# A change to a kernel

A Trainium2 kernel in Tile for eight cores. Each change is traced through the code before it is run; then its result is given, and at the end why.

## The inputs

From the reference program:

~~~python
kernel_name = 'mk_xattn_ffn_d1_seqx_r8_694b48'
~~~

The reference program's inputs, by name, type and shape, before any split over the cores:

~~~text
x: bfloat16 [8, 256, 128]
ctx_2048: bfloat16 [8, 512, 256]
L0_xattn_w_qkv: bfloat16 [384, 128]
L0_xattn_w_proj: bfloat16 [128, 128]
L0_xattn_b_proj: bfloat16 [128]
L0_ffn_conf_w: bfloat16 [8, 128]
L0_ffn_conf_b: bfloat16 [8]
L0_ffn_gate_w: bfloat16 [8, 512, 128]
L0_ffn_up_w: bfloat16 [8, 512, 128]
L0_ffn_down_w: bfloat16 [8, 128, 512]
L0_ffn_wealth: bfloat16 [8]
~~~

## The kernel

This version passes the check below.

~~~python
from concourse import bass, mybir
from concourse.masks import make_identity
F32 = mybir.dt.float32
BF = mybir.dt.bfloat16
ACT = mybir.ActivationFunctionType
ALU = mybir.AluOpType
AX = mybir.AxisListType
ENG = mybir.EngineType
SAFE = 60.0
GROUPS = [list(range(8))]
def input_shard_spec():
    d = ("core_a", "core_b", "hbm")
    return {
        "x": (d, None, None),
        "ctx_2048": (d, None, None),
        "L0_ffn_gate_w": (d, None, None),
        "L0_ffn_up_w": (d, None, None),
        "L0_ffn_down_w": (d, None, None),
    }
def kernel(tc, ins, outs):
    nc = tc.nc
    out = outs[0]
    x, ctx = ins["x"], ins["ctx_2048"]
    NI = 2
    with (
        tc.sbuf_pool(name="const", bufs=1) as cp,
        tc.sbuf_pool(name="work", bufs=3) as wp,
        tc.sbuf_pool(name="pexp", bufs=12) as pp,
        tc.psum_pool(name="psS", bufs=3) as psS,
        tc.psum_pool(name="psA", bufs=2) as psA,
    ):
        x_sb = cp.tile([128, 2, 128], BF, name="x_sb")
        wq_sb = cp.tile([128, 3, 128], BF, name="wq_sb")
        ctx_sb = cp.tile([128, 4, 256], BF, name="ctx_sb")
        nc.sync.dma_start(out=x_sb[:, 0, :], in_=x[0, 0:128, :])
        nc.sync.dma_start(out=wq_sb[:], in_=ins["L0_xattn_w_qkv"][:, :].rearrange("(t p) c -> p t c", p=128))
        nc.sync.dma_start(out=ctx_sb[:], in_=ctx[0].rearrange("(t p) c -> p t c", p=128))
        nc.sync.dma_start(out=x_sb[:, 1, :], in_=x[0, 128:256, :])
        gw_sb = cp.tile([128, 4, 128], BF, name="gw_sb")
        uw_sb = cp.tile([128, 4, 128], BF, name="uw_sb")
        dw_sb = cp.tile([128, 512], BF, name="dw_sb")
        nc.sync.dma_start(out=gw_sb[:], in_=ins["L0_ffn_gate_w"][0].rearrange("(t p) c -> p t c", p=128))
        nc.sync.dma_start(out=uw_sb[:], in_=ins["L0_ffn_up_w"][0].rearrange("(t p) c -> p t c", p=128))
        nc.sync.dma_start(out=dw_sb[:], in_=ins["L0_ffn_down_w"][0])
        wp_sb = cp.tile([128, 128], BF, name="wp_sb")
        nc.sync.dma_start(out=wp_sb[:], in_=ins["L0_xattn_w_proj"][:, :])
        cw_sb = cp.tile([8, 128], BF, name="cw_sb")
        nc.sync.dma_start(out=cw_sb[:], in_=ins["L0_ffn_conf_w"][:, :])
        bp_sb = cp.tile([128, 128], BF, name="bp_sb")
        nc.sync.dma_start(out=bp_sb[:], in_=ins["L0_xattn_b_proj"][:].partition_broadcast(128))
        cb_sb = cp.tile([128, 8], BF, name="cb_sb")
        nc.sync.dma_start(out=cb_sb[:], in_=ins["L0_ffn_conf_b"][:].partition_broadcast(128))
        we_sb = cp.tile([128, 8], BF, name="we_sb")
        nc.sync.dma_start(out=we_sb[:], in_=ins["L0_ffn_wealth"][:].partition_broadcast(128))
        with tc.manual_schedule(engines={ENG.PE, ENG.Activation, ENG.DVE, ENG.Pool}):
            ident = cp.tile([128, 128], BF, name="ident")
            maskf = cp.tile([128, 16, 128], BF, name="maskf")
            msk = cp.tile([128, 16], BF, name="msk")
            warm = cp.tile([128, 512], BF, name="warm")
            epst = cp.tile([128, 1], F32, name="epst")
            neghalf = cp.tile([128, 1], F32, name="neghalf")
            vx = cp.tile([128, 6, 16, 9], BF, name="vx")
            iota8 = cp.tile([128, 8], F32, name="iota8")
            nc.vector.memset(warm[:], 0.0)
            nc.vector.memset(epst[:], 1e-5)
            nc.gpsimd.memset(msk[:], 1.0)
            nc.gpsimd.affine_select(out=msk[:], in_=msk[:], pattern=[[-8, 16]], base=0, channel_multiplier=1, compare_op=ALU.is_ge, fill=0.0)
            nc.gpsimd.affine_select(out=msk[:], in_=msk[:], pattern=[[8, 16]], base=7, channel_multiplier=-1, compare_op=ALU.is_ge, fill=0.0)
            def mask_piece(i):
                nc.vector.tensor_copy(out=maskf[:, i * 4:i * 4 + 4, :], in_=msk[:, i * 4:i * 4 + 4].unsqueeze(2).to_broadcast([128, 4, 128]))
            make_identity(nc, ident[:])
            nc.gpsimd.memset(neghalf[:], -0.5)
            nc.gpsimd.memset(vx[:, :, :, 8:9], 1.0)
            nc.gpsimd.iota(iota8[:], pattern=[[1, 8]], base=0, channel_multiplier=0, allow_small_or_imprecise_dtypes=True)
            def ln_stats(src, tag, act=False, mid=()):
                mid = list(mid)
                st = wp.tile([128, 6], F32, name="st", tag="st" + tag)
                mv = wp.tile([128, 2], F32, name="mv", tag="mv" + tag)
                rs = wp.tile([128, 1], F32, name="rs", tag="rs" + tag)
                nc.vector.bn_stats(out=st[:], in_=src)
                if mid:
                    mid.pop(0)()
                nc.vector.bn_aggr(out=mv[:], in_=st[:])
                if act:
                    nc.scalar.activation(out=rs[:], in_=mv[:, 1:2], func=ACT.Sqrt, bias=epst[:])
                    if mid:
                        mid.pop(0)()
                    nc.vector.reciprocal(out=rs[:], in_=rs[:])
                else:
                    nc.vector.tensor_scalar(out=mv[:, 1:2], in0=mv[:, 1:2], scalar1=1e-5, scalar2=None, op0=ALU.add)
                    nc.gpsimd.tensor_tensor(out=rs[:], in0=mv[:, 1:2], in1=neghalf[:], op=ALU.pow)
                    if mid:
                        mid.pop(0)()
                return mv, rs
            def ln_apply(src, dst, mv, rs):
                nc.vector.tensor_scalar(out=dst, in0=src, scalar1=mv[:, 0:1], scalar2=rs[:], op0=ALU.subtract, op1=ALU.mult)
            xn = cp.tile([128, 2, 128], BF, name="xn")
            wqT = cp.tile([128, 3, 128], BF, name="wqT")
            kT = cp.tile([128, 768], BF, name="kT")
            xnT = cp.tile([128, 256], BF, name="xnT")
            qT = cp.tile([128, 256], BF, name="qT")
            qblk = cp.tile([128, 2, 16, 128], BF, name="qblk")
            def warm_up(n):
                ps = psS.tile([128, 2, 512], F32, name="wps", tag="s")
                for i in range(n):
                    nc.tensor.matmul(ps[:, 0, :], warm[:, 0:128], warm[:], start=True, stop=True)
            def xn_transpose(t):
                ps = psA.tile([128, 128], BF, name="pst", tag="a")
                nc.tensor.transpose(ps[:], xn[:, t, :], ident[:])
                nc.vector.tensor_copy(out=xnT[:, t * 128:(t + 1) * 128], in_=ps[:])
            def q_proj(t):
                qk = psA.tile([128, 128], F32, name="qk", tag="a")
                nc.tensor.matmul(qk[:], wqT[:, 0, :], xnT[:, t * 128:(t + 1) * 128], start=True, stop=True)
                nc.vector.tensor_copy(out=qT[:, t * 128:(t + 1) * 128], in_=qk[:])
            def q_block(t, hq, eng):
                eng.tensor_tensor(
                    out=qblk[:, t, hq * 4:hq * 4 + 4, :],
                    in0=qT[:, t * 128:(t + 1) * 128].unsqueeze(1).to_broadcast([128, 4, 128]),
                    in1=maskf[:, hq * 4:hq * 4 + 4, :], op=ALU.mult)
            NOP = lambda: None
            warm_up(6)
            mask_piece(0)
            mask_piece(1)
            mv0, rs0 = ln_stats(x_sb[:, 0, :], "a", True, mid=[NOP, lambda: mask_piece(2)])
            nc.scalar.preload_act_table_set("exp_and_others")
            ln_apply(x_sb[:, 0, :], xn[:, 0, :], mv0, rs0)
            ps = psS.tile([128, 3, 128], BF, name="pst", tag="s")
            for t in range(3):
                nc.tensor.transpose(ps[:, t, :], wq_sb[:, t, :], ident[:])
            nc.vector.tensor_copy(out=wqT[:, 0, :], in_=ps[:, 0, :])
            mask_piece(3)
            xn_transpose(0)
            mv1, rs1 = ln_stats(x_sb[:, 1, :], "a", False)
            psk = psS.tile([128, 4, 128], BF, name="pst", tag="s")
            for t in range(4):
                nc.tensor.transpose(psk[:, t, :], ctx_sb[:, t, 0:128], ident[:])
            nc.scalar.copy(out=kT[:, 0:512], in_=psk[:].rearrange("p a b -> p (a b)"))
            nc.scalar.copy(out=wqT[:, 1:3, :], in_=ps[:, 1:3, :])
            q_proj(0)
            nc.gpsimd.tensor_copy(out=vx[:, 0:4, :, 0:8], in_=ctx_sb[:, :, 128:256].rearrange("p t (h d) -> p t h d", d=8))
            SC = 8 ** -0.5
            x1 = cp.tile([128, 2, 128], F32, name="x1")
            x2 = cp.tile([128, 2, 128], BF, name="x2")
            x2T = cp.tile([128, 256], BF, name="x2T")
            comb = cp.tile([128, 2, 8], F32, name="comb")
            xb = cp.tile([128, 2, 128], F32, name="xb")
            ob = cp.tile([128, 2, 128], BF, name="ob")
            wT = cp.tile([128, 12, 128], BF, name="wT")
            wall = cp.tile([128, 8, 12, 128], BF, name="wall")
            wpT = cp.tile([128, 128], BF, name="wpT")
            cwT = cp.tile([128, 8], BF, name="cwT")
            def s_unit(t, j, mid=None, split=False):
                sp = psS.tile([128, 2, 512], F32, name="sp", tag="s")
                pe = pp.tile([128, 2, 4, 128], BF, name="pe", tag="pe")
                for b in range(2):
                    u = 2 * j + b
                    kt, hq = u // 4, u % 4
                    if mid:
                        mid(hq)
                    nc.tensor.matmul(sp[:, b, :], kT[:, kt * 128:(kt + 1) * 128],
                                     qblk[:, t, hq * 4:hq * 4 + 4, :].rearrange("p a b -> p (a b)"), start=True, stop=True)
                    if split:
                        nc.scalar.activation(out=pe[:, b].rearrange("p b c -> p (b c)"), in_=sp[:, b], func=ACT.Exp, scale=SC)
                if not split:
                    nc.scalar.activation(out=pe[:].rearrange("p a b c -> p a (b c)"), in_=sp[:], func=ACT.Exp, scale=SC)
                return pe
            def pv_unit(o, pe, j):
                for b in range(2):
                    u = 2 * j + b
                    kt, hq = u // 4, u % 4
                    for hh in range(4):
                        h = hq * 4 + hh
                        nc.tensor.matmul(o[:, h, :], pe[:, b, hh, :], vx[:, kt, h, :],
                                         start=(u == 0 and hh == 0), stop=(kt == 5), skip_group_check=True)
            def self_x():
                xn_transpose(1)
            def self_kq():
                qk = psA.tile([128, 2, 256], F32, name="qk", tag="a")
                nc.tensor.matmul(qk[:, 0, :], wqT[:, 1, :], xnT[:], start=True, stop=True)
                nc.tensor.matmul(qk[:, 1, 0:128], wqT[:, 0, :], xnT[:, 128:256], start=True, stop=True)
                nc.vector.tensor_copy(out=kT[:, 512:768], in_=qk[:, 0, :])
                nc.vector.tensor_copy(out=qT[:, 128:256], in_=qk[:, 1, 0:128])
            def self_v():
                vs = psA.tile([128, 2, 128], F32, name="vs", tag="a")
                for t in range(2):
                    nc.tensor.matmul(vs[:, t, :], xnT[:, t * 128:(t + 1) * 128], wqT[:, 2, :], start=True, stop=True)
                nc.vector.tensor_copy(out=vx[:, 4:6, :, 0:8], in_=vs[:].rearrange("p t (h d) -> p t h d", d=8))
            def wtrans(j):
                srcw = (gw_sb, uw_sb, dw_sb)[j]
                ps = psA.tile([128, 4, 128], BF, name="pst", tag="a")
                for t in range(4):
                    s = srcw[:, t, :] if j < 2 else srcw[:, t * 128:(t + 1) * 128]
                    nc.tensor.transpose(ps[:, t, :], s, ident[:])
                nc.vector.tensor_copy(out=wT[:, j * 4:j * 4 + 4, :], in_=ps[:])
            def wgather():
                with tc.collective(replica_groups=GROUPS, shared_outs=[wall[:]], sems=1) as cc:
                    cc.remote_dma_broadcast_einops(
                        wall[:].rearrange("p r a b -> p r (a b)"), wT[:].rearrange("p a b -> p (a b)"), remote_sem=cc.sems[0], repeat="R p f -> S p R f")
                    cc.wait_inc(cc.sems[0], 16, acquire=[wall[:]])
            def small_trans():
                ps = psA.tile([128, 2, 128], BF, name="pst", tag="a")
                nc.tensor.transpose(ps[:, 0, :], wp_sb[:], ident[:])
                nc.tensor.transpose(ps[:, 1, 0:8], cw_sb[:], ident[0:8, 0:8])
                nc.vector.tensor_copy(out=wpT[:], in_=ps[:, 0, :])
                nc.vector.tensor_copy(out=cwT[:], in_=ps[:, 1, 0:8])
                for t in range(2):
                    nc.gpsimd.tensor_tensor(out=xb[:, t, :], in0=x_sb[:, t, :], in1=bp_sb[:], op=ALU.add)
            def chain(t, o):
                S = {}
                def c0():
                    rd = wp.tile([128, 16], F32, name="rd")
                    nc.vector.reciprocal(out=rd[:], in_=o[:, :, 8])
                    a = wp.tile([128, 16, 8], BF, name="a")
                    nc.vector.tensor_tensor(out=a[:], in0=o[:, :, 0:8], in1=rd[:].unsqueeze(2).to_broadcast([128, 16, 8]), op=ALU.mult)
                    ps = psA.tile([128, 128], BF, name="pst", tag="a")
                    nc.tensor.transpose(ps[:], a[:].rearrange("p h d -> p (h d)"), ident[:])
                    S["aT"] = aT = wp.tile([128, 128], BF, name="aT")
                    nc.vector.tensor_copy(out=aT[:], in_=ps[:])
                def c1():
                    pj = psA.tile([128, 128], F32, name="pj", tag="a")
                    nc.tensor.matmul(pj[:], aT_fb[:, t * 128:(t + 1) * 128], wpT[:], start=True, stop=False)
                    nc.tensor.matmul(pj[:], S["aT"][:], wpT[:], start=False, stop=True)
                    nc.vector.tensor_tensor(out=x1[:, t, :], in0=pj[:], in1=xb[:, t, :], op=ALU.add)
                    mv, rs = ln_stats(x1[:, t, :], "b")
                    ln_apply(x1[:, t, :], x2[:, t, :], mv, rs)
                def c2():
                    ps = psA.tile([128, 128], BF, name="pst", tag="a")
                    nc.tensor.transpose(ps[:], x2[:, t, :], ident[:])
                    nc.vector.tensor_copy(out=x2T[:, t * 128:(t + 1) * 128], in_=ps[:])
                def c3():
                    lg = psA.tile([128, 8], F32, name="lg", tag="a")
                    nc.tensor.matmul(lg[:], x2T[:, t * 128:(t + 1) * 128], cwT[:], start=True, stop=True)
                    S["z"] = z = wp.tile([128, 8], F32, name="z")
                    nc.vector.tensor_tensor(out=z[:], in0=lg[:], in1=cb_sb[:], op=ALU.add)
                    nc.scalar.activation(out=z[:], in_=z[:], func=ACT.Tanh, scale=0.5)
                def c4():
                    z = S["z"]
                    nc.vector.tensor_scalar(out=z[:], in0=z[:], scalar1=0.5, scalar2=0.5, op0=ALU.mult, op1=ALU.add)
                    nc.vector.tensor_tensor(out=z[:], in0=z[:], in1=we_sb[:], op=ALU.mult)
                    m8 = wp.tile([128, 8], F32, name="m8")
                    i8 = wp.tile([128, 8], mybir.dt.uint32, name="i8")
                    nc.vector.max_with_indices(m8[:], i8[:], z[:])
                    S["idf"] = idf = wp.tile([128, 2], F32, name="idf")
                    nc.vector.tensor_copy(out=idf[:], in_=i8[:, 0:2])
                    S["dl"] = dl = wp.tile([128, 2], F32, name="dl")
                    nc.vector.tensor_tensor(out=dl[:, 0:1], in0=m8[:, 0:1], in1=m8[:, 1:2], op=ALU.subtract)
                    nc.vector.tensor_tensor(out=dl[:, 1:2], in0=m8[:, 1:2], in1=m8[:, 0:1], op=ALU.subtract)
                    nc.scalar.activation(out=dl[:], in_=dl[:], func=ACT.Tanh, scale=0.5)
                def c5():
                    dl, idf = S["dl"], S["idf"]
                    w12 = wp.tile([128, 2], F32, name="w12")
                    nc.vector.tensor_scalar(out=w12[:], in0=dl[:], scalar1=0.5, scalar2=0.5, op0=ALU.mult, op1=ALU.add)
                    c0_ = wp.tile([128, 8], F32, name="c0")
                    nc.vector.tensor_scalar(out=c0_[:], in0=iota8[:], scalar1=idf[:, 0:1], scalar2=w12[:, 0:1], op0=ALU.is_equal, op1=ALU.mult)
                    c1_ = wp.tile([128, 8], F32, name="c1")
                    nc.vector.tensor_scalar(out=c1_[:], in0=iota8[:], scalar1=idf[:, 1:2], scalar2=w12[:, 1:2], op0=ALU.is_equal, op1=ALU.mult)
                    nc.vector.tensor_tensor(out=comb[:, t, :], in0=c0_[:], in1=c1_[:], op=ALU.add)
                return [c0, c1, c2, c3, c4, c5]
            def f_gu(t, e):
                gu = psS.tile([128, 2, 4, 128], F32, name="gu", tag="s")
                for half in range(2):
                    for c in range(4):
                        nc.tensor.matmul(gu[:, half, c, :], wall[:, e, half * 4 + c, :], x2T[:, t * 128:(t + 1) * 128], start=True, stop=True)
                return gu
            def f_act(gu, tanh):
                sil = wp.tile([128, 4, 128], BF, name="sil")
                hh = wp.tile([128, 4, 128], BF, name="hh")
                if tanh:
                    nc.scalar.activation(out=sil[:], in_=gu[:, 0], func=ACT.Tanh, scale=0.5)
                    th = wp.tile([128, 4, 128], BF, name="th")
                    nc.vector.scalar_tensor_tensor(out=th[:], in0=sil[:], scalar=1.0, in1=gu[:, 0], op0=ALU.add, op1=ALU.mult)
                    nc.vector.scalar_tensor_tensor(out=hh[:], in0=gu[:, 1], scalar=0.5, in1=th[:], op0=ALU.mult, op1=ALU.mult)
                else:
                    nc.scalar.activation(out=sil[:], in_=gu[:, 0], func=ACT.Silu)
                    nc.vector.tensor_tensor(out=hh[:], in0=gu[:, 1], in1=sil[:], op=ALU.mult)
                return hh
            def f_down(t, e, hh):
                dn = psA.tile([128, 128], F32, name="dn", tag="a")
                for c in range(4):
                    nc.tensor.matmul(dn[:], hh[:, c, :], wall[:, e, 8 + c, :], start=(c == 0), stop=(c == 3))
                if e < 6:
                    sc = wp.tile([128, 128], F32, name="sc")
                    if e % 2 == 0 or e < NI:
                        nc.scalar.activation(out=sc[:], in_=dn[:], func=ACT.Copy, scale=comb[:, t, e:e + 1])
                    else:
                        nc.vector.tensor_scalar(out=sc[:], in0=dn[:], scalar1=comb[:, t, e:e + 1], scalar2=None, op0=ALU.mult)
                    nc.gpsimd.tensor_tensor(out=x1[:, t, :], in0=sc[:], in1=x1[:, t, :], op=ALU.add)
                else:
                    nc.vector.scalar_tensor_tensor(
                        out=(x1 if e < 7 else ob)[:, t, :], in0=dn[:], scalar=comb[:, t, e:e + 1], in1=x1[:, t, :], op0=ALU.mult, op1=ALU.add)
            every = cp.tile([128, 2, 8, 128], BF, name="every")
            def send(t):
                with tc.collective(replica_groups=GROUPS, shared_outs=[every[:, t]], sems=1) as cc:
                    cc.remote_dma_broadcast_einops(every[:, t], ob[:, t, :], remote_sem=cc.sems[0], repeat="R p f -> S p R f")
                    cc.wait_inc(cc.sems[0], 16, acquire=[every[:, t]])
                nc.sync.dma_start(out=out[:, t * 128:(t + 1) * 128, :].rearrange("b p c -> p b c"), in_=every[:, t])
            sq = cp.tile([128, 1024], BF, name="sq")
            nmax = cp.tile([16, 4], F32, name="nmax")
            okt = cp.tile([16, 2], BF, name="okt")
            flag = cp.tile([1, 1], mybir.dt.int32, name="flag")
            af = cp.tile([128, 2, 16, 8], BF, name="af")
            aT_fb = cp.tile([128, 256], BF, name="aT_fb")
            def sq_ctx():
                nc.vector.tensor_tensor(out=sq[:, 0:512], in0=kT[:, 0:512], in1=kT[:, 0:512], op=ALU.mult)
            def sq_self():
                nc.gpsimd.memset(okt[:, 1:2], 1.0)
                nc.gpsimd.memset(aT_fb[:], 0.0)
                nc.vector.tensor_tensor(out=sq[:, 512:768], in0=kT[:, 512:768], in1=kT[:, 512:768], op=ALU.mult)
                nc.vector.tensor_tensor(out=sq[:, 768:1024], in0=qT[:], in1=qT[:], op=ALU.mult)
            def norm_ctx():
                pn = psA.tile([16, 512], F32, name="pn", tag="a")
                nc.tensor.matmul(pn[:], msk[:], sq[:, 0:512], start=True, stop=True)
                nc.vector.tensor_reduce(out=nmax[:, 0:1], in_=pn[:], axis=AX.X, op=ALU.max)
            def norm_self():
                pn = psA.tile([16, 2, 256], F32, name="pn", tag="a")
                nc.tensor.matmul(pn[:].rearrange("p a b -> p (a b)"), msk[:], sq[:, 512:1024], start=True, stop=True)
                nc.vector.tensor_reduce(out=nmax[:, 1:3], in_=pn[:], axis=AX.X, op=ALU.max)
                nc.vector.tensor_tensor(out=nmax[:, 3:4], in0=nmax[:, 0:1], in1=nmax[:, 1:2], op=ALU.max)
                nc.vector.tensor_tensor(out=nmax[:, 3:4], in0=nmax[:, 3:4], in1=nmax[:, 2:3], op=ALU.mult)
                nc.vector.tensor_scalar(out=okt[:, 0:1], in0=nmax[:, 3:4], scalar1=8.0 * SAFE * SAFE, scalar2=None, op0=ALU.is_le)
            def norm_flag():
                pf = psA.tile([1, 1], F32, name="pf", tag="a")
                nc.tensor.matmul(pf[:], okt[:, 0:1], okt[:, 1:2], start=True, stop=True)
                nc.vector.tensor_scalar(out=flag[:], in0=pf[:], scalar1=15.5, scalar2=None, op0=ALU.is_lt)
            def true_max_attention(done):
                with tc.For_i(0, 16) as h:
                    for t in range(2):
                        sp = psS.tile([128, 2, 512], F32, name="sp", tag="s")
                        sf = sp[:].rearrange("p a b -> p (a b)")
                        ql = qblk[:, t, bass.ds(h, 1), :].rearrange("p a b -> p (a b)")
                        nc.tensor.matmul(sf[:, 0:512], ql, kT[:, 0:512], start=True, stop=True)
                        nc.tensor.matmul(sf[:, 512:768], ql, kT[:, 512:768], start=True, stop=True)
                        nm = wp.tile([128, 1], F32, name="nm")
                        nc.vector.tensor_reduce(out=nm[:], in_=sf[:, 0:768], axis=AX.X, op=ALU.max)
                        nc.vector.tensor_scalar(out=nm[:], in0=nm[:], scalar1=-SC, scalar2=None, op0=ALU.mult)
                        pq = wp.tile([128, 768], BF, name="pq")
                        nc.scalar.activation(out=pq[:], in_=sf[:, 0:768], func=ACT.Exp, scale=SC, bias=nm[:])
                        pt = psS.tile([128, 6, 128], BF, name="pt", tag="s")
                        for kt in range(6):
                            nc.tensor.transpose(pt[:, kt, :], pq[:, kt * 128:(kt + 1) * 128], ident[:])
                        pT = wp.tile([128, 6, 128], BF, name="pT")
                        nc.vector.tensor_copy(out=pT[:], in_=pt[:])
                        of = psS.tile([128, 9], F32, name="of", tag="s")
                        for kt in range(6):
                            nc.tensor.matmul(of[:], pT[:, kt, :], vx[:, kt, bass.ds(h, 1), :].rearrange("p a b -> p (a b)"), start=(kt == 0), stop=(kt == 5))
                        rf = wp.tile([128, 1], F32, name="rf")
                        nc.vector.reciprocal(out=rf[:], in_=of[:, 8:9])
                        nc.vector.tensor_scalar(out=af[:, t, bass.ds(h, 1), :].rearrange("p a b -> p (a b)"), in0=of[:, 0:8], scalar1=rf[:], scalar2=None, op0=ALU.mult)
                for t in range(2):
                    pt = psS.tile([128, 128], BF, name="pt", tag="s")
                    nc.tensor.transpose(pt[:], af[:, t].rearrange("p h d -> p (h d)"), ident[:])
                    nc.vector.tensor_copy(out=aT_fb[:, t * 128:(t + 1) * 128], in_=pt[:])
                nc.vector.memset(kT[:], 0.0)
                nc.vector.memset(qblk[:], 0.0)
                nc.vector.memset(vx[:, :, :, 0:8], 0.0)
                for pe in done:
                    nc.vector.memset(pe[:], 1.0)
            pes = {}
            def pv_some(o, t, n):
                for _ in range(n):
                    if (t, nxt[0]) in pes and nxt[0] < 12:
                        pv_unit(o, pes.pop((t, nxt[0])), nxt[0])
                        nxt[0] += 1
            def do_if():
                fv = nc.values_load(flag[0:1, 0:1], min_val=0, max_val=1, skip_runtime_bounds_check_because="only whether it is zero is used")
                with tc.If(fv, preferred_fallthrough_block=False):
                    true_max_attention([pes[k] for k in sorted(pes)])
            nxt = [0]
            qb = lambda hq: q_block(0, hq, nc.vector)
            def qb_first(hq):
                qb(hq)
                if hq == 1:
                    ln_apply(x_sb[:, 1, :], xn[:, 1, :], mv1, rs1)
            pes[0, 0] = s_unit(0, 0, mid=qb_first, split=True)
            pes[0, 1] = s_unit(0, 1, mid=qb)
            sq_ctx()
            self_x()
            pes[0, 2] = s_unit(0, 2)
            self_kq()
            norm_ctx()
            pes[0, 3] = s_unit(0, 3)
            sq_self()
            norm_self()
            pes[0, 4] = s_unit(0, 4)
            wtrans(0)
            norm_flag()
            pes[0, 5] = s_unit(0, 5)
            wtrans(1)
            self_v()
            pes[0, 6] = s_unit(0, 6)
            wtrans(2)
            small_trans()
            do_if()
            wgather()
            o0 = psA.tile([128, 16, 9], F32, name="o", tag="a")
            for hq in range(4):
                q_block(1, hq, nc.vector)
            for j in range(7, 12):
                pes[0, j] = s_unit(0, j)
                pv_some(o0, 0, 2 if j > 7 else 1)
            ch = chain(0, o0)
            gq = {}
            pes[1, 0] = s_unit(1, 0)
            pv_some(o0, 0, 2)
            pes[1, 1] = s_unit(1, 1)
            pv_some(o0, 0, 2)
            nxt = [0]
            o1 = None
            for j in range(2, 12):
                pes[1, j] = s_unit(1, j)
                if j == 2:
                    ch[0]()
                    o1 = psA.tile([128, 16, 9], F32, name="o", tag="a")
                if 3 <= j < 8:
                    ch[j - 2]()
                pv_some(o1, 1, 2 if j in (3, 5) else 1)
                if j in (6, 8) and NI:
                    e = (j - 6) // 2
                    gq[e] = f_act(f_gu(0, e), True)
                if j in (8, 10) and NI:
                    e = (j - 8) // 2
                    f_down(0, e, gq[e])
            ch1 = chain(1, o1)
            units = [(0, e) for e in range(NI, 8)] + [(1, e) for e in range(8)]
            n = len(units)
            gus, hhs = {}, {}
            pv_some(o1, 1, 1)
            gus[0] = f_gu(*units[0])
            pv_some(o1, 1, 1)
            ch1[0]()
            gus[1] = f_gu(*units[1])
            gus[2] = f_gu(*units[2])
            ch1[1]()
            for k in range(n):
                hhs[k] = f_act(gus.pop(k), False)
                if k == 1:
                    ch1[2]()
                if k == 2:
                    ch1[3]()
                if k == 3:
                    ch1[4]()
                if k == 4:
                    ch1[5]()
                t, e = units[k]
                f_down(t, e, hhs.pop(k))
                if e == 7:
                    send(t)
                if k + 3 < n:
                    gus[k + 3] = f_gu(*units[k + 3])
~~~

## The check

Each version is built for the chip and then run in the instruction-level simulator with its race detector on. The run must end, and the outputs must be finite and agree with the reference within bounds. A version can fail by a data race, a semaphore race, a deadlock, NaN or inf, wrong values, a read of memory that it has not written, or a refusal by the build. The simulator fills memory that was never written with NaN and refuses most reads of bytes that still belong to an earlier tile. Tile gives a tile its slot at its first write; tiles of one tag take their slots in the order in which the code first writes them, while other ready work may be reordered; a deadlock over slots is found when the kernel is built.

## Change 1, to the kernel above

~~~diff
--- before.py
+++ after.py
@@ -21,11 +21,11 @@
     nc = tc.nc
     out = outs[0]
     x, ctx = ins["x"], ins["ctx_2048"]
-    NI = 2
+    NI = 3
     with (
         tc.sbuf_pool(name="const", bufs=1) as cp,
         tc.sbuf_pool(name="work", bufs=3) as wp,
-        tc.sbuf_pool(name="pexp", bufs=12) as pp,
+        tc.sbuf_pool(name="pexp", bufs=9) as pp,
         tc.psum_pool(name="psS", bufs=3) as psS,
         tc.psum_pool(name="psA", bufs=2) as psA,
     ):
@@ -149,21 +149,24 @@
             wall = cp.tile([128, 8, 12, 128], BF, name="wall")
             wpT = cp.tile([128, 128], BF, name="wpT")
             cwT = cp.tile([128, 8], BF, name="cwT")
-            def s_unit(t, j, mid=None, split=False):
-                sp = psS.tile([128, 2, 512], F32, name="sp", tag="s")
-                pe = pp.tile([128, 2, 4, 128], BF, name="pe", tag="pe")
+            sps, pes = {}, {}
+            def s_mm(g, mid=None):
+                t, j = divmod(g, 12)
+                sps[g] = sp = psS.tile([128, 2, 512], F32, name="sp", tag="s")
                 for b in range(2):
-                    u = 2 * j + b
-                    kt, hq = u // 4, u % 4
+                    kt, hq = divmod(2 * j + b, 4)
                     if mid:
                         mid(hq)
                     nc.tensor.matmul(sp[:, b, :], kT[:, kt * 128:(kt + 1) * 128],
                                      qblk[:, t, hq * 4:hq * 4 + 4, :].rearrange("p a b -> p (a b)"), start=True, stop=True)
-                    if split:
+            def s_exp(g, split=False):
+                sp = sps.pop(g)
+                pes[g] = pe = pp.tile([128, 2, 4, 128], BF, name="pe", tag="pe")
+                if split:
+                    for b in range(2):
                         nc.scalar.activation(out=pe[:, b].rearrange("p b c -> p (b c)"), in_=sp[:, b], func=ACT.Exp, scale=SC)
-                if not split:
+                else:
                     nc.scalar.activation(out=pe[:].rearrange("p a b c -> p a (b c)"), in_=sp[:], func=ACT.Exp, scale=SC)
-                return pe
             def pv_unit(o, pe, j):
                 for b in range(2):
                     u = 2 * j + b
@@ -207,47 +210,59 @@
                     nc.gpsimd.tensor_tensor(out=xb[:, t, :], in0=x_sb[:, t, :], in1=bp_sb[:], op=ALU.add)
             def chain(t, o):
                 S = {}
-                def c0():
+                def d0():
                     rd = wp.tile([128, 16], F32, name="rd")
                     nc.vector.reciprocal(out=rd[:], in_=o[:, :, 8])
-                    a = wp.tile([128, 16, 8], BF, name="a")
+                    S["a"] = a = wp.tile([128, 16, 8], BF, name="a")
                     nc.vector.tensor_tensor(out=a[:], in0=o[:, :, 0:8], in1=rd[:].unsqueeze(2).to_broadcast([128, 16, 8]), op=ALU.mult)
+                def p1():
                     ps = psA.tile([128, 128], BF, name="pst", tag="a")
-                    nc.tensor.transpose(ps[:], a[:].rearrange("p h d -> p (h d)"), ident[:])
+                    nc.tensor.transpose(ps[:], S["a"][:].rearrange("p h d -> p (h d)"), ident[:])
                     S["aT"] = aT = wp.tile([128, 128], BF, name="aT")
                     nc.vector.tensor_copy(out=aT[:], in_=ps[:])
-                def c1():
+                def p2a():
                     pj = psA.tile([128, 128], F32, name="pj", tag="a")
                     nc.tensor.matmul(pj[:], aT_fb[:, t * 128:(t + 1) * 128], wpT[:], start=True, stop=False)
                     nc.tensor.matmul(pj[:], S["aT"][:], wpT[:], start=False, stop=True)
                     nc.vector.tensor_tensor(out=x1[:, t, :], in0=pj[:], in1=xb[:, t, :], op=ALU.add)
-                    mv, rs = ln_stats(x1[:, t, :], "b")
-                    ln_apply(x1[:, t, :], x2[:, t, :], mv, rs)
-                def c2():
+                    S["st"] = st = wp.tile([128, 6], F32, name="st", tag="stb")
+                    nc.vector.bn_stats(out=st[:], in_=x1[:, t, :])
+                def p2b():
+                    S["mv"] = mv = wp.tile([128, 2], F32, name="mv", tag="mvb")
+                    S["rs"] = rs = wp.tile([128, 1], F32, name="rs", tag="rsb")
+                    nc.vector.bn_aggr(out=mv[:], in_=S["st"][:])
+                    nc.vector.tensor_scalar(out=mv[:, 1:2], in0=mv[:, 1:2], scalar1=1e-5, scalar2=None, op0=ALU.add)
+                    nc.gpsimd.tensor_tensor(out=rs[:], in0=mv[:, 1:2], in1=neghalf[:], op=ALU.pow)
+                def p2c():
+                    ln_apply(x1[:, t, :], x2[:, t, :], S["mv"], S["rs"])
+                def p3():
                     ps = psA.tile([128, 128], BF, name="pst", tag="a")
                     nc.tensor.transpose(ps[:], x2[:, t, :], ident[:])
                     nc.vector.tensor_copy(out=x2T[:, t * 128:(t + 1) * 128], in_=ps[:])
-                def c3():
+                def p4():
                     lg = psA.tile([128, 8], F32, name="lg", tag="a")
                     nc.tensor.matmul(lg[:], x2T[:, t * 128:(t + 1) * 128], cwT[:], start=True, stop=True)
                     S["z"] = z = wp.tile([128, 8], F32, name="z")
                     nc.vector.tensor_tensor(out=z[:], in0=lg[:], in1=cb_sb[:], op=ALU.add)
+                def p5():
+                    z = S["z"]
                     nc.scalar.activation(out=z[:], in_=z[:], func=ACT.Tanh, scale=0.5)
-                def c4():
-                    z = S["z"]
                     nc.vector.tensor_scalar(out=z[:], in0=z[:], scalar1=0.5, scalar2=0.5, op0=ALU.mult, op1=ALU.add)
                     nc.vector.tensor_tensor(out=z[:], in0=z[:], in1=we_sb[:], op=ALU.mult)
+                def p6():
+                    z = S["z"]
                     m8 = wp.tile([128, 8], F32, name="m8")
                     i8 = wp.tile([128, 8], mybir.dt.uint32, name="i8")
-                    nc.vector.max_with_indices(m8[:], i8[:], z[:])
-                    S["idf"] = idf = wp.tile([128, 2], F32, name="idf")
-                    nc.vector.tensor_copy(out=idf[:], in_=i8[:, 0:2])
+                    nc.vector.max(out=m8[:], in_=z[:])
                     S["dl"] = dl = wp.tile([128, 2], F32, name="dl")
                     nc.vector.tensor_tensor(out=dl[:, 0:1], in0=m8[:, 0:1], in1=m8[:, 1:2], op=ALU.subtract)
                     nc.vector.tensor_tensor(out=dl[:, 1:2], in0=m8[:, 1:2], in1=m8[:, 0:1], op=ALU.subtract)
+                    nc.vector.max_index(i8[:], m8[:], z[:])
+                    S["idf"] = idf = wp.tile([128, 2], F32, name="idf")
+                    nc.vector.tensor_copy(out=idf[:], in_=i8[:, 0:2])
+                def p7():
+                    dl, idf = S["dl"], S["idf"]
                     nc.scalar.activation(out=dl[:], in_=dl[:], func=ACT.Tanh, scale=0.5)
-                def c5():
-                    dl, idf = S["dl"], S["idf"]
                     w12 = wp.tile([128, 2], F32, name="w12")
                     nc.vector.tensor_scalar(out=w12[:], in0=dl[:], scalar1=0.5, scalar2=0.5, op0=ALU.mult, op1=ALU.add)
                     c0_ = wp.tile([128, 8], F32, name="c0")
@@ -255,32 +270,42 @@
                     c1_ = wp.tile([128, 8], F32, name="c1")
                     nc.vector.tensor_scalar(out=c1_[:], in0=iota8[:], scalar1=idf[:, 1:2], scalar2=w12[:, 1:2], op0=ALU.is_equal, op1=ALU.mult)
                     nc.vector.tensor_tensor(out=comb[:, t, :], in0=c0_[:], in1=c1_[:], op=ALU.add)
-                return [c0, c1, c2, c3, c4, c5]
+                return dict(d0=d0, p1=p1, p2a=p2a, p2b=p2b, p2c=p2c, p3=p3, p4=p4, p5=p5, p6=p6, p7=p7)
             def f_gu(t, e):
                 gu = psS.tile([128, 2, 4, 128], F32, name="gu", tag="s")
                 for half in range(2):
                     for c in range(4):
                         nc.tensor.matmul(gu[:, half, c, :], wall[:, e, half * 4 + c, :], x2T[:, t * 128:(t + 1) * 128], start=True, stop=True)
                 return gu
-            def f_act(gu, tanh):
-                sil = wp.tile([128, 4, 128], BF, name="sil")
-                hh = wp.tile([128, 4, 128], BF, name="hh")
+            F = {}
+            def f_gu_(u):
+                F[u] = {"gu": f_gu(*u)}
+            def f_silu(u, tanh=False):
+                F[u]["sil"] = sil = wp.tile([128, 4, 128], BF, name="sil")
                 if tanh:
-                    nc.scalar.activation(out=sil[:], in_=gu[:, 0], func=ACT.Tanh, scale=0.5)
+                    nc.scalar.activation(out=sil[:], in_=F[u]["gu"][:, 0], func=ACT.Tanh, scale=0.5)
+                else:
+                    nc.scalar.activation(out=sil[:], in_=F[u]["gu"][:, 0], func=ACT.Silu)
+            def f_mul(u, tanh=False):
+                gu, sil = F[u]["gu"], F[u]["sil"]
+                F[u]["hh"] = hh = wp.tile([128, 4, 128], BF, name="hh")
+                if tanh:
                     th = wp.tile([128, 4, 128], BF, name="th")
                     nc.vector.scalar_tensor_tensor(out=th[:], in0=sil[:], scalar=1.0, in1=gu[:, 0], op0=ALU.add, op1=ALU.mult)
                     nc.vector.scalar_tensor_tensor(out=hh[:], in0=gu[:, 1], scalar=0.5, in1=th[:], op0=ALU.mult, op1=ALU.mult)
                 else:
-                    nc.scalar.activation(out=sil[:], in_=gu[:, 0], func=ACT.Silu)
                     nc.vector.tensor_tensor(out=hh[:], in0=gu[:, 1], in1=sil[:], op=ALU.mult)
-                return hh
-            def f_down(t, e, hh):
-                dn = psA.tile([128, 128], F32, name="dn", tag="a")
+            def f_down(u):
+                t, e = u
+                F[u]["dn"] = dn = psA.tile([128, 128], F32, name="dn", tag="a")
                 for c in range(4):
-                    nc.tensor.matmul(dn[:], hh[:, c, :], wall[:, e, 8 + c, :], start=(c == 0), stop=(c == 3))
+                    nc.tensor.matmul(dn[:], F[u]["hh"][:, c, :], wall[:, e, 8 + c, :], start=(c == 0), stop=(c == 3))
+            def f_acc(u):
+                t, e = u
+                dn = F.pop(u)["dn"]
                 if e < 6:
                     sc = wp.tile([128, 128], F32, name="sc")
-                    if e % 2 == 0 or e < NI:
+                    if e % 2 == 0 and e >= NI:
                         nc.scalar.activation(out=sc[:], in_=dn[:], func=ACT.Copy, scale=comb[:, t, e:e + 1])
                     else:
                         nc.vector.tensor_scalar(out=sc[:], in0=dn[:], scalar1=comb[:, t, e:e + 1], scalar2=None, op0=ALU.mult)
@@ -322,7 +347,7 @@
                 pf = psA.tile([1, 1], F32, name="pf", tag="a")
                 nc.tensor.matmul(pf[:], okt[:, 0:1], okt[:, 1:2], start=True, stop=True)
                 nc.vector.tensor_scalar(out=flag[:], in0=pf[:], scalar1=15.5, scalar2=None, op0=ALU.is_lt)
-            def true_max_attention(done):
+            def true_max_attention():
                 with tc.For_i(0, 16) as h:
                     for t in range(2):
                         sp = psS.tile([128, 2, 512], F32, name="sp", tag="s")
@@ -335,115 +360,116 @@
                         nc.vector.tensor_scalar(out=nm[:], in0=nm[:], scalar1=-SC, scalar2=None, op0=ALU.mult)
                         pq = wp.tile([128, 768], BF, name="pq")
                         nc.scalar.activation(out=pq[:], in_=sf[:, 0:768], func=ACT.Exp, scale=SC, bias=nm[:])
-                        pt = psS.tile([128, 6, 128], BF, name="pt", tag="s")
+                        pt = psA.tile([128, 6, 128], BF, name="pt", tag="a")
                         for kt in range(6):
                             nc.tensor.transpose(pt[:, kt, :], pq[:, kt * 128:(kt + 1) * 128], ident[:])
                         pT = wp.tile([128, 6, 128], BF, name="pT")
                         nc.vector.tensor_copy(out=pT[:], in_=pt[:])
-                        of = psS.tile([128, 9], F32, name="of", tag="s")
+                        of = psA.tile([128, 9], F32, name="of", tag="a")
                         for kt in range(6):
                             nc.tensor.matmul(of[:], pT[:, kt, :], vx[:, kt, bass.ds(h, 1), :].rearrange("p a b -> p (a b)"), start=(kt == 0), stop=(kt == 5))
                         rf = wp.tile([128, 1], F32, name="rf")
                         nc.vector.reciprocal(out=rf[:], in_=of[:, 8:9])
                         nc.vector.tensor_scalar(out=af[:, t, bass.ds(h, 1), :].rearrange("p a b -> p (a b)"), in0=of[:, 0:8], scalar1=rf[:], scalar2=None, op0=ALU.mult)
                 for t in range(2):
-                    pt = psS.tile([128, 128], BF, name="pt", tag="s")
+                    pt = psA.tile([128, 128], BF, name="pt", tag="a")
                     nc.tensor.transpose(pt[:], af[:, t].rearrange("p h d -> p (h d)"), ident[:])
                     nc.vector.tensor_copy(out=aT_fb[:, t * 128:(t + 1) * 128], in_=pt[:])
                 nc.vector.memset(kT[:], 0.0)
                 nc.vector.memset(qblk[:], 0.0)
                 nc.vector.memset(vx[:, :, :, 0:8], 0.0)
-                for pe in done:
+                for pe in pes.values():
                     nc.vector.memset(pe[:], 1.0)
-            pes = {}
-            def pv_some(o, t, n):
-                for _ in range(n):
-                    if (t, nxt[0]) in pes and nxt[0] < 12:
-                        pv_unit(o, pes.pop((t, nxt[0])), nxt[0])
-                        nxt[0] += 1
-            def do_if():
-                fv = nc.values_load(flag[0:1, 0:1], min_val=0, max_val=1, skip_runtime_bounds_check_because="only whether it is zero is used")
-                with tc.If(fv, preferred_fallthrough_block=False):
-                    true_max_attention([pes[k] for k in sorted(pes)])
-            nxt = [0]
+                for sp in sps.values():
+                    nc.vector.memset(sp[:], 0.0)
             qb = lambda hq: q_block(0, hq, nc.vector)
             def qb_first(hq):
                 qb(hq)
                 if hq == 1:
                     ln_apply(x_sb[:, 1, :], xn[:, 1, :], mv1, rs1)
-            pes[0, 0] = s_unit(0, 0, mid=qb_first, split=True)
-            pes[0, 1] = s_unit(0, 1, mid=qb)
+            def qb_one(hq):
+                q_block(1, hq, nc.vector)
+            def do_if():
+                fv = nc.values_load(flag[0:1, 0:1], min_val=0, max_val=1, skip_runtime_bounds_check_because="only whether it is zero is used")
+                with tc.If(fv, preferred_fallthrough_block=False):
+                    true_max_attention()
+            O = {}
+            def pv(g):
+                t, j = divmod(g, 12)
+                if j == 0:
+                    O[t] = psA.tile([128, 16, 9], F32, name="o", tag="a")
+                pv_unit(O[t], pes.pop(g), j)
+            C = {}
+            def ch(t, n):
+                def f():
+                    if t not in C:
+                        C[t] = chain(t, O[t])
+                    C[t][n]()
+                return f
+            def fn(f, *a):
+                return lambda: f(*a)
+            u0, u1, u2, u3 = (0, 0), (0, 1), (0, 2), (0, 3)
+            items = {
+                0: [self_kq, norm_ctx],
+                1: [sq_self, norm_self],
+                2: [fn(wtrans, 0), fn(qb_one, 0), norm_flag],
+                3: [fn(wtrans, 1), fn(qb_one, 1)],
+                4: [self_v, fn(wtrans, 2), fn(qb_one, 2), fn(qb_one, 3)],
+                5: [small_trans, do_if, wgather],
+                6: [fn(pv, 0)],
+                7: [fn(pv, 1), fn(pv, 2)],
+                8: [fn(pv, 3), fn(pv, 4)],
+                9: [fn(pv, 5), fn(pv, 6)],
+                10: [fn(pv, 7), fn(pv, 8)],
+                11: [fn(pv, 9), fn(pv, 10)],
+                12: [fn(pv, 11), ch(0, "d0")],
+                13: [ch(0, "p1"), fn(pv, 12)],
+                14: [ch(0, "p2a"), ch(0, "p2b"), fn(pv, 13)],
+                15: [ch(0, "p2c"), fn(pv, 14)],
+                16: [ch(0, "p3"), fn(pv, 15)],
+                17: [ch(0, "p4"), fn(f_gu_, u0), fn(pv, 16)],
+                18: [ch(0, "p5"), ch(0, "p6"), fn(f_silu, u0, True), fn(f_mul, u0, True), fn(pv, 17)],
+                19: [ch(0, "p7"), fn(f_gu_, u1), fn(f_down, u0), fn(f_acc, u0), fn(pv, 18)],
+                20: [fn(f_silu, u1, True), fn(f_mul, u1, True), fn(pv, 19)],
+                21: [fn(f_gu_, u2), fn(f_down, u1), fn(f_acc, u1), fn(pv, 20)],
+                22: [fn(f_silu, u2, True), fn(f_mul, u2, True), fn(pv, 21)],
+                23: [fn(f_gu_, u3), fn(pv, 22), fn(f_down, u2), fn(f_acc, u2)],
+            }
+            s_mm(0, qb_first)
+            s_mm(1, qb)
             sq_ctx()
-            self_x()
-            pes[0, 2] = s_unit(0, 2)
-            self_kq()
-            norm_ctx()
-            pes[0, 3] = s_unit(0, 3)
-            sq_self()
-            norm_self()
-            pes[0, 4] = s_unit(0, 4)
-            wtrans(0)
-            norm_flag()
-            pes[0, 5] = s_unit(0, 5)
-            wtrans(1)
-            self_v()
-            pes[0, 6] = s_unit(0, 6)
-            wtrans(2)
-            small_trans()
-            do_if()
-            wgather()
-            o0 = psA.tile([128, 16, 9], F32, name="o", tag="a")
-            for hq in range(4):
-                q_block(1, hq, nc.vector)
-            for j in range(7, 12):
-                pes[0, j] = s_unit(0, j)
-                pv_some(o0, 0, 2 if j > 7 else 1)
-            ch = chain(0, o0)
-            gq = {}
-            pes[1, 0] = s_unit(1, 0)
-            pv_some(o0, 0, 2)
-            pes[1, 1] = s_unit(1, 1)
-            pv_some(o0, 0, 2)
-            nxt = [0]
-            o1 = None
-            for j in range(2, 12):
-                pes[1, j] = s_unit(1, j)
-                if j == 2:
-                    ch[0]()
-                    o1 = psA.tile([128, 16, 9], F32, name="o", tag="a")
-                if 3 <= j < 8:
-                    ch[j - 2]()
-                pv_some(o1, 1, 2 if j in (3, 5) else 1)
-                if j in (6, 8) and NI:
-                    e = (j - 6) // 2
-                    gq[e] = f_act(f_gu(0, e), True)
-                if j in (8, 10) and NI:
-                    e = (j - 8) // 2
-                    f_down(0, e, gq[e])
-            ch1 = chain(1, o1)
+            xn_transpose(1)
+            s_mm(2)
+            for g in range(24):
+                s_exp(g, split=(g == 0))
+                if 3 <= g + 2 < 24 and g >= 1:
+                    s_mm(g + 2)
+                for f in items[g]:
+                    f()
+            pv(23)
             units = [(0, e) for e in range(NI, 8)] + [(1, e) for e in range(8)]
             n = len(units)
-            gus, hhs = {}, {}
-            pv_some(o1, 1, 1)
-            gus[0] = f_gu(*units[0])
-            pv_some(o1, 1, 1)
-            ch1[0]()
-            gus[1] = f_gu(*units[1])
-            gus[2] = f_gu(*units[2])
-            ch1[1]()
-            for k in range(n):
-                hhs[k] = f_act(gus.pop(k), False)
-                if k == 1:
-                    ch1[2]()
-                if k == 2:
-                    ch1[3]()
-                if k == 3:
-                    ch1[4]()
-                if k == 4:
-                    ch1[5]()
-                t, e = units[k]
-                f_down(t, e, hhs.pop(k))
-                if e == 7:
-                    send(t)
-                if k + 3 < n:
-                    gus[k + 3] = f_gu(*units[k + 3])
+            f_gu_(units[1])
+            ch(1, "d0")()
+            f_gu_(units[2])
+            ch(1, "p1")()
+            post = {0: ["p2a"], 1: ["p2b", "p2c"], 2: ["p3"], 3: ["p4"], 4: ["p5", "p6"], 5: ["p7"]}
+            for k in range(n + 1):
+                if k < n:
+                    f_silu(units[k])
+                if k in post and post[k][0] in ("p2a",):
+                    for c in post[k]:
+                        ch(1, c)()
+                if k < n:
+                    f_mul(units[k])
+                if k >= 1:
+                    f_down(units[k - 1])
+                if k in post and post[k][0] not in ("p2a",):
+                    for c in post[k]:
+                        ch(1, c)()
+                if k >= 1:
+                    f_acc(units[k - 1])
+                    if units[k - 1][1] == 7:
+                        send(units[k - 1][0])
+                    if k + 2 < n:
+                        f_gu_(units[k + 2])
~~~

### Trace

1. Hunks in diff order.
 - `NI = 3`, and `pexp` goes from 12 to 9 buffers.
 - `s_unit` splits into `s_mm` (psS tag "s") and `s_exp` (tag "pe"), keyed by g in 0..23.
 - `chain` splits into d0, p1, p2a, p2b, p2c, p3..p7, sharing tiles through `S`. `max_with_indices` becomes `max` plus `max_index`.
 - `f_act` and `f_down` split into `f_silu`, `f_mul`, `f_down`, `f_acc` through dict `F`. The rule choosing ACT or DVE for `sc` changes.
 - In `true_max_attention`, `pt` and `of` move to psA, and pending `sps` are set to zero.
 - The driver becomes a table `items` with a three-deep score pipeline and a skewed FFN loop.

2. PSUM space. A tag "s" slot is [128,2,512] fp32, 4 KiB, two banks; three make six banks. A tag "a" slot is at most 2 KiB, one bank; two make two. The total is eight of eight banks, unchanged. The moved `pt` is 6*128*2 = 1536 bytes and `of` is 36 bytes, so neither enlarges psA. In SBUF `pexp` loses three tiles of 2 KiB per partition, while the remaining tags keep their shapes.

3. psS slots at the start. Does a third `s_mm` before any exp find a slot? The earlier tag "s" tiles are `wps`, `ps` and `psk`. `psk` is last read by `nc.scalar.copy(out=kT[:, 0:512]...` and `ps` by `nc.scalar.copy(out=wqT[:, 1:3, :]...`, both earlier in code. So g=0,1,2 fill three slots, with every release already issued.

4. psS slots in the loop. At g=0 `s_exp(0)` runs and no `s_mm` follows, since `3 <= g + 2` is false. At g=1 exp(1) precedes `s_mm(3)`; afterwards 2 and 3 are live. In general g+1 and g+2 are live, leaving one slot.
 - At g=17, 18 and 19 plus gu(u0) make three. At g=18 exp(18) releases one before `s_mm(20)`, then `f_mul` ends gu(u0).
 - g=19 holds 20, 21 and gu(u1); g=21 holds 22, 23 and gu(u2). At g=23 gu(u3) stands alone.
 - After the loop `units[1]` and `units[2]` make three. k=0 ends the first and k=1 the second, before `f_gu_(units[3])`. The last is k=10, which issues `units[12]`; n is 5+8 = 13, so every unit gets one gu.
 No allocation depends on a later release in code order.

5. psA slots. O[0] is first written at `pv(0)` in item 6. Items 7 to 11 write no other psA tile. d0 reads O[0] in item 12, after `pv(11)`. In item 13 `p1` takes the free slot, then `pv(12)` writes O[1] in the slot d0 released. Afterwards one slot serves pj, p3's ps, lg and dn in turn: item 14 reads pj in p2a, item 17 reads lg in p4, and items 19, 21 and 23 pair `f_down` with `f_acc`. At k=2 and k=3 of the final loop dn stays live across p3's ps or p4's lg, which needs two slots; O[1] was ended by `ch(1, "d0")()`, so both are available. No slot cycle appears.

6. Accumulation flags in O. `start=(u == 0 and hh == 0)` clears the bits of one bank, and later columns overwrite and then add. The Trainium skill's PSUM page states that a second `first_mm` in that bank × quadrant clears an open group's bits. O occupies 576 bytes of its own one-bank slot, so interleaved psA tiles land in the other bank. Per t the calls run j=0..11 in order: 0, 1-2, 3-4, ..., 11, then 12..23 one by one. The sums are complete when d0 reads.

7. pe lifetimes. Seven tiles (0..6) are live at g=6 before pv(0). At g=7 seven remain (1..7), then the count falls through the two-per-item trips. Nine buffers exceed the peak. Each `pes.pop(g)` follows `s_exp(g)`: pv(10) is in item 11, pv(22) in item 23, pv(23) after the loop.

8. First writers of moved reads.
 - `xn[:, 1]` is written in `qb_first` at hq 1 within `s_mm(0)`; `xn_transpose(1)` follows, then `self_kq` in item 0.
 - kT 512:768 comes from item 0, first read by g=8 at j=8 (u=16, kt=4), issued at g=6.
 - qT's second half comes from item 0; `qb_one` runs in items 2, 3 and 4; `s_mm(12)` is issued at g=10.
 - vx 4:6 is written by `self_v` in item 4, first read by pv(8) in item 10.
 - wT parts are written in items 2, 3 and 4; `wgather` is in item 5, and wall is first read in item 17.
 - wpT, cwT and xb come from `small_trans` in item 5; p2a is in item 14. `aT_fb` is zeroed in `sq_self`, item 1.
 Every named byte has its writer earlier.

9. Norm test. `norm_ctx` uses `sq_ctx` output, issued before the loop. `norm_self` follows `sq_self` in item 1, and `norm_flag` is in item 2. `do_if` then reads a written `flag`.

10. The conditional block. At item 5, pes holds 0..5 and sps holds 6 and 7. Could the block lack a psS slot? Two are held and the third is free after exp(5); `sp` uses it once per t, ending with the `pq` activation. pt and of use psA's two slots before any O exists. After the fallback, remaining scores must be zero: `nc.vector.memset(sp[:], 0.0)` covers 6 and 7, zeroed kT and qblk cover the rest, and pe 0..5 become ones. The denominators are then positive with zero numerators, so p2a adds only `aT_fb`. The memset writes fp32 into PSUM from VectorE, which the PSUM page allows. qblk for t=1 is now written before this block reads it.

11. The chain split. p2b repeats bn_aggr, the epsilon add and the Pool `pow` of `ln_stats` with act False, and p2c applies. p5 keeps z's tanh and affine. In p6 `max` writes m8 from eight values, and `max_index(i8, m8, z)` takes those maxima and z; i8 is uint32 as before. Operand order in `max_index` is not printed elsewhere; (indices, maxima, values) is consistent with its use. dl and idf reach p7 through S. The t=0 chain ends in item 19 before `f_acc(u0)`, which reads `comb[:, 0, 0]`.

12. FFN ordering for t=1. p3 runs at k=2; `f_gu_(units[5])`, which is (1,0), is issued at k=3, so x2T's second half exists. `comb[:, 1]` is written by p7 at k=5; `f_acc(units[5])` is at k=6. `hh` spans from k to k+1 with three buffers, and `sil` ends within the trip.
 The arithmetic for t=0 and e<3 is 0.5·g·(tanh(g/2)+1)·u, equal to silu(g)·u. Each scalar_tensor_tensor has one PSUM tensor and one SBUF tensor, within the PSUM page's limit of one PSUM tensor input.

13. Tail. Expert 7 for t=0 is units[4]; its acc at k=5 writes ob, then `send(0)`. At k=13 only `f_down(units[12])`, `f_acc` and `send(1)` run; `k < n` guards the silu and mul. Experts 0..7 accumulate exactly once per t: u0..u2 in items, (0,3..7) and (1,0..7) in the loop. The new `sc` rule only picks ACT for e=4 and DVE for 0..3 and 5; both may read PSUM, while Pool adds from SBUF only.

14. Weighing. Slot counts, producers, expert coverage and the fallback all close. The riskiest new access is the third live psS tile beside two pending score tiles at g=17, 19 and 21, closed by `sp = sps.pop(g)` and the exp preceding `s_mm(g + 2)`. The remaining doubt is the unseen signature of `max_index`. The forecast is a pass.

Verdict before the run: it passes the check (chance of passing: 87 in 100).

### Result

The version deadlocked.

~~~text
concourse.bass_interp.DeadlockException: Deadlock detected!
Tile sp_343 (needed by I-331, BassTileLoopBlock from kernel.py::351) is waiting for a slot of tag 's' of pool 'psS' (bufs=3); only 2 of that tag's slots are held (by sp_296, sp_313), but this control-flow block can't start until as many are free as its body uses.
If the tiles on a line above must be live at the same time, raise bufs= for their tag or give some of them another tag.
Core 0 deadlocked waiting for tile slot sp_343 (space=PSUM, bytes=524288, tag=Some("s_psS_104")) in instruction I-331
Core 0, ins I-398, InstMatmult from kernel.py::376 deadlocked waiting for instruction I-369, InstTensorScalarPtr from kernel.py::373 to complete in instruction I-398
Core 0, ins I-398, InstMatmult from kernel.py::376 deadlocked waiting for instruction I-331, BassTileLoopBlock from kernel.py::351 to start in instruction I-398
Core 0, ins I-398, InstMatmult from kernel.py::376 deadlocked waiting for instruction I-388, InstMatmult from kernel.py::370 to start in instruction I-398
Core 0, ins I-399, InstTensorCopy from kernel.py::377 deadlocked waiting for instruction I-398, InstMatmult from kernel.py::376 to complete in instruction I-399
Core 0, ins I-399, InstTensorCopy from kernel.py::377 deadlocked waiting for instruction I-331, BassTileLoopBlock from kernel.py::351 to start in instruction I-399
Core 0, ins I-399, InstTensorCopy from kernel.py::377 deadlocked waiting for instruction I-388, InstMatmult from kernel.py::370 to start in instruction I-399
Core 0, ins I-401, InstMatmult from kernel.py::376 deadlocked waiting for instruction I-396, InstTensorScalarPtr from kernel.py::373 to complete in instruction I-401
Core 0, ins I-401, InstMatmult from kernel.py::376 deadlocked waiting for instruction I-398, InstMatmult from kernel.py::376 to start in instruction I-401
[cut]
~~~

## Trying a fix

Step 10 asked for a free psS slot and counted one `sp` at a time; that count is the fault. The message names `sp_343`, needed by I-331, the `For_i` block at line 351. Item 5 runs `do_if` after `s_exp(5)` and `s_mm(7)`, so scores 6 and 7 hold two of three slots; they are likely `sp_296` and `sp_313`. One slot is free, but the body makes two tag "s" tiles, one per `t`, and the block must find all the slots its body uses free before it starts. The lines about I-398, I-399 and I-401 (376, 377) only wait behind it; the list is cut. The change set this off by running `s_mm(g + 2)` ahead of `do_if`. A repair must make the body need one slot. Sharing one `sp` over both `t` does so and keeps the lookahead. Tag "a" has no tile held there, so `pt` and `of` stay.

~~~diff
--- before.py
+++ after.py
@@ -350,6 +350,6 @@
             def true_max_attention():
                 with tc.For_i(0, 16) as h:
+                    sp = psS.tile([128, 2, 512], F32, name="sp", tag="s")
                     for t in range(2):
-                        sp = psS.tile([128, 2, 512], F32, name="sp", tag="s")
                         sf = sp[:].rearrange("p a b -> p (a b)")
                         ql = qblk[:, t, bass.ds(h, 1), :].rearrange("p a b -> p (a b)")
~~~

The loop body now has one tag "s" tile, so the single free slot suffices while scores 6 and 7 stay pending. The matmuls of `t` = 1 wait for the reduce and exp of `t` = 0 on the same bytes, and those do not depend on later work. No space is added. The risks are a stricter slot count for tag "a", where the body makes four tiles over two free slots, and a later fault in the driver hidden so far. A pass is likely. Chance of passing: 83 in 100.

The patched version passed the check.

The run confirms that a body with one "s" tile fits in the one free slot; the patched version was not run on a chip. The patch cures the fault for the check and keeps the lookahead and the fallback. It adds no real ordering: the matmuls of `t` = 1 already stood behind the transposes of `pq` for `t` = 0 in TensorE's queue, and those wait for the exp. One sentence of the try was too strict: a repair need not make the body need one slot, since entering the block with one score tile fewer pending would also leave room for two. The code shows no other place to mend.

## Why change 1 failed

The rule that decides is given by the message: this control-flow block, the `For_i` at line 351, cannot start until as many slots of tag "s" are free as its body uses. One free slot was not enough for the two tiles of the unrolled body, although their uses do not overlap; with one tile in the body it was enough. What counts is slots, not tiles: the body makes four tag "a" tiles over that tag's two slots, and the patched version passed because both were free at entry.

The two holders are released only by `s_exp(6)` and `s_exp(7)`, which come after `do_if`, and the `tc.If` arm around the loop also writes them through `nc.vector.memset(sp[:], 0.0)`. So each side waits for the other.

In the passing kernel `s_unit` issued the exp with its matmuls, so no score tile was pending at `do_if`.

On a chip. The build stops while the instructions are being ordered, so no program exists and nothing reaches a chip.

The trace in hindsight. Step 10 went wrong. It asked the right question, counted two held and one free correctly, and closed it with "`sp` uses it once per t, ending with the `pq` activation". That assumed that the t=0 and t=1 tiles could take turns in the one free slot, as straight-line code might. The block's demand had to be set against the slots free at entry.

Step 4's closing "No allocation depends on a later release in code order" is false for the same reason. Step 14 repeated this and ranked the FFN trips g=17, 19 and 21 as riskiest instead of `do_if`. Step 8 also has two slips that do no harm: kT 512:768 is first read by `sq_self` in item 1, and vx 4:6 is first read, when the fallback runs, by the loop in item 5. Both reads still follow their writers. The `max_index` doubt of steps 11 and 14 is not the fault: the patched version leaves that call in place, and it passed.

To carry over. When a software pipeline keeps tiles pending across a Tile `If` or `For_i`, compare the slots of each tag left free at entry with what the whole unrolled body uses, rather than counting on its tiles to reuse one free slot in turn. A body with no `If` or `For_i` nested in it may make more tiles than a tag has slots, as long as all of that tag's slots are free at entry and no more of its tiles must be live at the same time than the tag has slots.
